# Conditioned transformer block: self-attention, cross-attention and GELU MLP over 16 batches

A Trainium2 kernel in raw Bass, and a series of changes to it. Each change is traced through the code, then its result is given.

The kernel runs in phases (conditioning, weight splitting, self-attention, cross-attention, MLP), and in each phase every engine has its own instruction stream ordered against the others only by counted semaphores. `bodies` pipelines the batches: in the attention phases one body attends for batch `b`, prepares the keys and values of `b.plus(1)`, finishes `b.plus(-1)`, and in the cross phase normalizes the context of `b.plus(2)`. Each cross body walks 16 head steps, in which PE writes scores to `sc_ps`, DVE takes the row maximum, ACT exponentiates, PE transposes and multiplies by `vt`, and DVE normalizes into `ou`, which the Pool stores. The fills listed in `FILL` pass one at a time through the single PSUM bank `pj_ps`, and `bank_free` makes PE wait for the DVE read of the fill before. The layer-norm chain runs DVE statistics, Pool inverse deviation, DVE negative mean and ACT in-place update of `c_in`, linked by `mvs`, `rstd`, `nmr` and `chat`.

## The inputs

The reference program's inputs, by name, type and shape:

~~~text
x: float32 [16, 224, 512]
cond_1024: float32 [16, 512]
ctx_1024: float32 [16, 750, 512]
L0_xcond_W_mod: float32 [512, 3072]
L0_xcond_b_mod: float32 [3072]
L0_xcond_W_qkv: float32 [512, 1536]
L0_xcond_b_qkv: float32 [1536]
L0_xcond_W_proj: float32 [512, 512]
L0_xcond_b_proj: float32 [512]
L0_xcond_W_qc: float32 [512, 512]
L0_xcond_b_qc: float32 [512]
L0_xcond_W_kvc: float32 [512, 1024]
L0_xcond_b_kvc: float32 [1024]
L0_xcond_W_cproj: float32 [512, 512]
L0_xcond_b_cproj: float32 [512]
L0_xcond_W_mlp1: float32 [512, 2048]
L0_xcond_b_mlp1: float32 [2048]
L0_xcond_W_mlp2: float32 [2048, 512]
L0_xcond_b_mlp2: float32 [512]
~~~

## The kernel

This version passes the check below. Parts that the changes do not touch are left out, as marked.

~~~python
from contextlib import ExitStack
import concourse.bass as bass
from concourse import mybir
ALU = mybir.AluOpType
ACT = mybir.ActivationFunctionType
F32 = mybir.dt.float32
F32R = mybir.dt.float32r
AX_X = mybir.AxisListType.X
P = 128
B, N, H = 16, 224, 512
S = 750
NH, HD = 16, 32
MLP = 4 * H
KC = H // P
HPG = P // HD
QT, QN = 2, N // 2
ST, SN = 6, S // 6
SHALF = (376, S - 376)
TERMS = 3
SCALE = float(HD) ** -0.5
EPS = 1e-6
SHIFT_A, SCALE_A, GATE_A, SHIFT_M, SCALE_M, GATE_M = range(6)
# ... lines 23 to 26 left out
    def plus(self, d):
        return Batch(self.c + d, self.i)
    def index(self):
        return self.i * 2 + self.c
    def n(self, per, k):
        return self.i * (2 * per) + (self.c * per + k)
    def pair(self, per, k=0):
        return self.i * per + ((self.c // 2) * per + k)
def wait(eng, sem, value):
    if not (isinstance(value, int) and value <= 0):
        eng.wait_ge(sem, value)
# ... lines 38 to 41 left out
def alloc(nc, ctx, phase):
    def sb(name, shape, dt=F32):
        return ctx.enter_context(nc.sbuf_tensor(f"{phase}_{name}", shape, dt))
    def ps(name, shape=(P, 512)):
        return ctx.enter_context(nc.psum_tensor(f"{phase}_{name}", list(shape), F32))
    sems = []
    def sem(name):
        sems.append(nc.alloc_semaphore(f"{phase}_{name}"))
        return sems[-1]
# ... lines 51 to 61 left out
        def _(pool):
            pool.memset(ident[:], 0.0)
            pool.memset(select[:], 1.0)
            pool.memset(neg_half[:], -0.5)
            pool.memset(eps[:], EPS).then_inc(filled, 1)
            pool.wait_ge(filled, 1)
            pool.affine_select(out=ident[:], in_=ident[:], compare_op=ALU.not_equal, fill=1.0, base=0,
                               pattern=[[-1, P]], channel_multiplier=1)
            pool.affine_select(out=select[:], in_=select[:], compare_op=ALU.is_ge, fill=0.0, base=0,
                               pattern=[[1, P]], channel_multiplier=-HD).then_inc(shaped, 1)
            pool.wait_ge(shaped, 1)
            pool.affine_select(out=select[:], in_=select[:], compare_op=ALU.is_ge, fill=0.0, base=HD - 1,
                               pattern=[[-1, P]], channel_multiplier=HD).then_inc(shaped, 1)
            pool.wait_ge(shaped, 2)
def condition_phase(nc, cond_t, w_mod, b_mod, gates, mod_t, ident):
    NM = 6 * H
    with ExitStack() as ctx:
# ... lines 79 to 94 left out
        ORDER = [SHIFT_A, SCALE_A, SHIFT_M, SCALE_M, GATE_A, GATE_M]
        block = ctx.enter_context(nc.Block())
        @block.sync
        def _(sp):
            sp.dma_start(c_in[:], cond_t).then_inc(cond_in, 16)
            sp.dma_start(bm[:], b_mod.rearrange("(a n) -> a n", a=1).broadcast_to([B, NM])).then_inc(bm_in, 16)
            for m in ORDER:
                sp.dma_start(wm[:, m], w_mod[:, m * H:(m + 1) * H].rearrange("(k p) n -> p k n", p=P)).then_inc(wm_in[m], 16)
            sp.wait_ge(rows_done, 6)
            for n, m in enumerate((GATE_A, GATE_M)):
                sp.dma_start(gates[n], rows[:, m * H:(m + 1) * H]).then_inc(gates_out, 16)
            sp.wait_ge(gates_out, 32)
        @block.scalar
        def _(act):
            act.wait_ge(cond_in, 16)
            act.activation(c_exp[:], c_in[:], ACT.Exp, scale=-1.0).then_inc(exp_done, 1)
        @block.vector
        def _(dve):
            dve.wait_ge(exp_done, 1)
            dve.tensor_scalar(c_den[:], c_exp[:], 1.0, None, ALU.add).then_inc(den_done, 1)
            dve.wait_ge(den_done, 1)
            dve.reciprocal(c_inv[:], c_den[:]).then_inc(inv_done, 1)
            dve.wait_ge(inv_done, 1)
            dve.tensor_tensor(c_silu[:], c_in[:], c_inv[:], ALU.mult).then_inc(silu_done, 1)
            dve.wait_ge(bm_in, 16)
            for n, m in enumerate(ORDER):
                dve.wait_ge(acc_done, n + 1)
                at = slice(m * H, (m + 1) * H)
                one = 1.0 if m in (SCALE_A, SCALE_M) else 0.0
                dve.scalar_tensor_tensor(out=rows[:, at], in0=acc[m][0:B, :], scalar=one, in1=bm[:, at],
                                         op0=ALU.add, op1=ALU.add).then_inc(rows_done, 1)
            dve.wait_ge(cols_done, 1)
            dve.tensor_copy(mod_t[:], cols[:, 0:4 * KC * B].rearrange("p (m b) -> p m b", b=B)).then_inc(mod_done, 1)
            dve.wait_ge(mod_done, 1)
        @block.tensor
        def _(pe):
            pe.wait_ge(silu_done, 1)
            for m in ORDER:
                pe.wait_ge(wm_in[m], 16)
                for k in range(KC):
                    last = pe.matmul(acc[m][0:B, :], c_silu[:, k], wm[:, m, k], start=k == 0, stop=k == KC - 1)
                last.then_inc(acc_done, 1)
            pe.wait_ge(rows_done, 4)
            for n, m in enumerate((SHIFT_A, SCALE_A, SHIFT_M, SCALE_M)):
                for k in range(KC):
                    at = (n * KC + k) * B
                    last = pe.transpose(cols[:, at:at + B], rows[:, m * H + k * P:m * H + (k + 1) * P], ident[0:B, 0:B])
            last.then_inc(cols_done, 1)
def split_weights(nc, phase, parts):
    RING = 4
# ... lines 145 to 157 left out
        def _(sp):
            for t, item in enumerate(items):
                src, _, _, st, _ = views(item, t % RING)
                wait(sp, low_done, t - RING + 1)
                sp.dma_start(st, src).then_inc(w_in[t % RING], 16)
        @block.scalar
        def _(act):
            for t, item in enumerate(items):
                _, hi, _, st, f = views(item, t % RING)
                act.wait_ge(w_in[t % RING], 16 * (t // RING + 1))
                act.activation(hi, st, ACT.Identity, scale=f).then_inc(high_done, 1)
        @block.vector
        def _(dve):
            for t, item in enumerate(items):
                _, hi, lo, st, f = views(item, t % RING)
                dve.wait_ge(high_done, t + 1)
                dve.scalar_tensor_tensor(out=lo, in0=st, scalar=f, in1=hi.bitcast(F32), op0=ALU.mult,
                                         op1=ALU.subtract).then_inc(low_done, 1)
# ... lines 176 to 181 left out
        def _(sp):
            for dst, src in pairs:
                sp.dma_start(dst, src).then_inc(small_in, 16)
            sp.wait_ge(small_in, 16 * len(pairs))
def self_phase(nc, x, w_qkv, b_qkv_t, w_proj, b_proj, w_qc, b_qc_t, gates, x1, qc, mod_t, ident, select, neg_half, eps):
    with ExitStack() as ctx:
# ... lines 188 to 245 left out
        STACK = 16 * HPG * TERMS
        block = ctx.enter_context(nc.Block())
        def bodies(eng, body):
            body(Batch(0), True, True, False)
            body(Batch(1), True, True, True)
            with eng.Fori(0, (B - 4) // 2) as i:
                body(Batch(2, i), True, True, True)
                body(Batch(3, i), True, True, True)
            body(Batch(B - 2), True, True, True)
            body(Batch(B - 1), True, False, True)
            body(Batch(B), False, False, True)
# ... lines 257 to 323 left out
            def score(b, h):
                if h == 0:
                    pe.wait_ge(k_stacked[b.par], b.pair(STACK, STACK))
                    pe.wait_ge(q_stacked[b.par], b.pair(STACK, STACK))
                wait(pe, exped, b.n(NH, h - 1))
                g, j = h // HPG, h % HPG
                for t in range(QT):
                    last = pe.matmul(sc_ps[h % 2][0:QN, t * N:(t + 1) * N], qst[:, b.par, j, g, t * QN:(t + 1) * QN],
                                     kst[:, b.par, j, g, :], start=True, stop=True)
                last.then_inc(scored, 1)
# ... lines 334 to 434 left out
        def _(dve):
            def stats(b, src, ready, value, st, mv, s_stats, s_mv):
                for t in range(QT):
                    dve.wait_ge(ready, value(t))
                    last = dve.bn_stats(st[:, t], src[:, t])
                last.then_inc(s_stats, 1)
                dve.wait_ge(s_stats, b.n(1, 1))
                dve.memset(turn[:], 0.0)
                for t in range(QT):
                    last = dve.bn_aggr(mv[:, t], st[:, t])
                last.then_inc(s_mv, 1)
            def neg_mean(b, mv, rs, nm, s_rstd, s_nmr):
                dve.wait_ge(s_rstd, b.n(1, 1))
                dve.scalar_tensor_tensor(out=nm[:], in0=mv[:, :, 0], scalar=-1.0, in1=rs[:], op0=ALU.mult, op1=ALU.mult).then_inc(s_nmr, 1)
            def modulate(b):
                wait(dve, xT_l, b.n(1, 0))
# ... lines 451 to 456 left out
                last.then_inc(xT_v, 1)
            def lows(b, c, high, low, bias, first_chunk):
                dve.wait_ge(high, b.n(2, c + 1))
                for m in range(2):
                    last = dve.scalar_tensor_tensor(out=nat[1][:, 2 * c + m], in0=pj_ps[c][:, m * N:(m + 1) * N],
                                                    scalar=bias[:, first_chunk + m:first_chunk + m + 1],
                                                    in1=nat[0][:, 2 * c + m].bitcast(F32), op0=ALU.add, op1=ALU.subtract)
                last.then_inc(low, 1)
            def add_bias(b, t):
                dve.wait_ge(proj_ps, b.n(2, t + 1))
                wait(dve, x1_out, b.n(32, 0))
                dve.tensor_tensor(y[:, t], pj_ps[t][0:QN, :], bproj[:], ALU.add).then_inc(proj_done, 1)
            def low_o(b):
                for g in range(KC):
# ... lines 471 to 473 left out
            def low_y(b):
                for c in range(2):
                    dve.wait_ge(yT_h, b.n(2, c + 1))
                    dve.tensor_tensor(yT[1][:, 2 * c:2 * c + 2], pj_ps[c][:, 0:2 * N].rearrange("p (m n) -> p m n", m=2),
                                      yT[0][:, 2 * c:2 * c + 2].bitcast(F32), ALU.subtract).then_inc(yT_l, 1)
            def row_max(b, h):
                dve.wait_ge(scored, b.n(NH, h + 1))
                wait(dve, exped, b.n(NH, h - 1))
                dve.tensor_reduce(nmax[:, h % 2], sc_ps[h % 2][0:QN, 0:QT * N].rearrange("p (t k) -> p t k", t=QT), AX_X, ALU.max,
                                  negate=True).then_inc(maxed, 1)
            def copy_p(b, h):
                dve.wait_ge(pT_ps, b.n(NH, h + 1))
                if h % HPG == 0:
                    wait(dve, pv_done, b.n(KC, h // HPG))
                dve.tensor_copy(prT[:, h % HPG], tr_ps[h % 2][0:QN, 0:QT * N].rearrange("p (k t) -> p k t", k=QT)).then_inc(pT_done, 1)
            def invert(b, g):
                dve.wait_ge(exped, b.n(NH, HPG * g + HPG))
                wait(dve, rT_ps, b.n(KC, g))
                dve.reciprocal(rinv[:], rsum[:, g % 2]).then_inc(inverted, 1)
            def normalize(b, g):
                dve.wait_ge(rb_done, b.n(KC, g + 1))
                dve.wait_ge(pv_done, b.n(KC, g + 1))
                if g == 0:
                    wait(dve, oT_l, b.n(KC, 0))
                dve.tensor_tensor(ou[:, g], o_ps[:, 0:N], rb[:], ALU.mult).then_inc(o_done, 1)
# ... lines 499 to 549 left out
        def _(act):
            def apply_ln(b, src, dst, rs, nm, s_nmr, s_out):
                act.wait_ge(s_nmr, b.n(1, 1))
                for t in range(QT):
                    last = act.activation(dst[:, t], src[:, t], ACT.Identity, bias=nm[:, t:t + 1], scale=rs[:, t:t + 1])
                last.then_inc(s_out, 1)
            def high_x(b):
                act.wait_ge(xT_v, b.n(1, 1))
                wait(act, v_ps, b.n(2, 0))
                act.copy(xT[0][:], xv[:]).then_inc(xT_h, 1)
            def highs(b, c, ready, high, bias, first_chunk):
                act.wait_ge(ready, b.n(2, c + 1))
                for m in range(2):
                    last = act.activation(nat[0][:, 2 * c + m], pj_ps[c][:, m * N:(m + 1) * N], ACT.Identity,
                                          bias=bias[:, first_chunk + m:first_chunk + m + 1])
                last.then_inc(high, 1)
            def copy_v(b, t):
                act.wait_ge(v_ps, b.n(2, t + 1))
                wait(act, pv_done, b.n(KC, -KC))
                act.copy(vt[:, b.par, t], pj_ps[t][0:QN, :]).then_inc(v_done, 1)
            def exps(b, h):
                act.wait_ge(maxed, b.n(NH, h + 1))
                wait(act, pT_ps, b.n(NH, h - 1))
                if h % HPG == 0:
                    wait(act, inverted, b.n(KC, h // HPG - 1))
                for t in range(QT):
                    last = act.activation(pr[:, h % 2, t], sc_ps[h % 2][0:QN, t * N:(t + 1) * N], ACT.Exp,
                                          bias=nmax[:, h % 2, t:t + 1], accum_out=rsum[:, (h // HPG) % 2, h % HPG, t:t + 1])
                last.then_inc(exped, 1)
            def copy_rT(b, g):
                act.wait_ge(rT_ps, b.n(KC, g + 1))
                wait(act, rb_ps, b.n(KC, g))
                act.copy(rT[:], r_ps[0:HPG, 0:N]).then_inc(rT_done, 1)
            def copy_rb(b, g):
                act.wait_ge(rb_ps, b.n(KC, g + 1))
                wait(act, o_done, b.n(KC, g))
                act.copy(rb[:], r_ps[:, 0:N]).then_inc(rb_done, 1)
            def highs_o(b):
                wait(act, c_ps, b.n(2, 0))
                for g in range(KC):
                    act.wait_ge(o_done, b.n(KC, g + 1))
                    act.activation(yT[0][:, g], ou[:, g], ACT.Identity, bias=bqkv[:, 2 * KC + g:2 * KC + g + 1]).then_inc(oT_h, 1)
            def highs_y(b):
                act.wait_ge(proj_ps, b.n(2, 2))
                for c in range(2):
                    act.wait_ge(yT_ps, b.n(2, c + 1))
                    act.copy(yT[0][:, 2 * c:2 * c + 2], pj_ps[c][:, 0:2 * N].rearrange("p (m n) -> p m n", m=2)).then_inc(yT_h, 1)
            def body(b, att, nxt, prv):
                a, z = b.plus(1), b.plus(-1)
                for h in range(NH):
# ... lines 600 to 615 left out
                    if nxt and h in (4, 5):
                        if h == 4:
                            act.wait_ge(q_stacked[b.par], b.pair(STACK, STACK))
                            wait(act, qc_out, z.n(32, 0))
                        highs(a, h - 4, k_ps, k_h, bqkv, KC + 2 * (h - 4))
                    if nxt and h in (9, 10):
                        if h == 9:
                            act.wait_ge(k_stacked[a.par], a.pair(STACK, STACK))
                        highs(a, h - 9, q_ps, q_h, bqs, 2 * (h - 9))
                    if prv and h == 10:
# ... lines 626 to 628 left out
                    if prv and h in (14, 15):
                        if nxt and h == 14:
                            act.wait_ge(q_stacked[a.par], a.pair(STACK, STACK))
                        if not nxt and h == 14:
                            act.wait_ge(qc_out, z.n(32, 0))
# ... lines 634 to 650 left out
        def _(pool):
            def rstd(b, mv, ve, rs, s_mv, s_ve, s_rstd):
                pool.wait_ge(s_mv, b.n(1, 1))
                pool.tensor_tensor(ve[:], mv[:, :, 1], eps[0:QN, 0:QT], ALU.add).then_inc(s_ve, 1)
                pool.wait_ge(s_ve, b.n(1, 1))
                pool.tensor_tensor(rs[:], ve[:], neg_half[0:QN, 0:QT], ALU.pow).then_inc(s_rstd, 1)
            def low_x(b):
                pool.wait_ge(xT_h, b.n(1, 1))
# ... lines 659 to 680 left out
def cross_phase(nc, ctx_in_dram, w_kvc, b_kvc_t, qc, o_dram, ident, select, neg_half, eps):
    with ExitStack() as ctx:
# ... lines 683 to 693 left out
        pr = sb("pr", [QN, 2, QT, S])
        prT = sb("prT", [SN, HPG, ST, N])
        ou = sb("ou", [P, 2, N])
        nmax = sb("nmax", [QN, 2, QT])
        rsum = sb("rsum", [QN, 2, HPG, QT])
        rinv = sb("rinv", [QN, HPG, QT])
        rT = sb("rT", [HPG, N])
        rb = sb("rb", [P, N])
        st = sb("st", [SN, ST, 6])
        turn = sb("turn", [1, 1])
        mv = sb("mv", [SN, ST, 2])
        ve, rs, nm = sb("ve", [SN, ST]), sb("rs", [SN, ST]), sb("nm", [SN, ST])
        sc_ps = [ps(f"sc_ps{i}", (P, 1024)) for i in range(QT)]
        tr_ps = [ps(f"tr_ps{i}") for i in range(2)]
        pj_ps = ps("pj_ps")
        or_ps = ps("or_ps")
        SC0 = 512 - SHALF[0]
        R0 = 256
        c_loaded, stats_done, mvs, vareps, rstd, nmr, chat = (sem(s) for s in ("c_loaded", "stats_done", "mvs", "vareps", "rstd", "nmr", "chat"))
        cT_ps, cT_h, cT_l = sem("cT_ps"), sem("cT_h"), sem("cT_l")
        k_ps, k_h, k_l = sem("k_ps"), sem("k_h"), sem("k_l")
        v_ps, v_done = sem("v_ps"), sem("v_done")
        k_stacked = [sem(f"k_stacked{g}") for g in range(KC)]
        q_stacked = [sem(f"q_stacked{g}") for g in range(KC)]
        scored_t = [sem(f"scored_t{t}") for t in range(QT)]
        maxed, exped, pT_ps = sem("maxed"), sem("exped"), sem("pT_ps")
        pT_dve, pT_act = sem("pT_dve"), sem("pT_act")
        pv_done, inverted, rT_ps, rT_done, rb_ps, rb_done, o_done = (sem(s) for s in ("pv_done", "inverted", "rT_ps", "rT_done", "rb_ps", "rb_done", "o_done"))
        o_out = [sem(f"o_out{i}") for i in range(2)]
        STACK, QSTACK = 16 * HPG * TERMS, 16 * TERMS
        HALVES = ((0, SHALF[0]), (SHALF[0], SHALF[1]))
        FILL = [[("c", 0), ("c", 1)], [("c", 2), ("c", 3)], [("c", 4), ("c", 5)], [("v", 0)],
                [("k", 0, 0)], [("k", 0, 1)], [("v", 1)], [("k", 1, 0)], [("k", 1, 1)], [("k", 2, 0)],
                [("k", 2, 1), ("v", 2)], [("v", 3)], [("k", 3, 0)], [("k", 3, 1)], [("v", 4)], [("v", 5)]]
        ORDER = [f for step in FILL for f in step]
        block = ctx.enter_context(nc.Block())
        def bodies(eng, body):
            body(Batch(0), True, True, False)
            body(Batch(1), True, True, True)
            with eng.Fori(0, (B - 4) // 2) as i:
                body(Batch(2, i), True, True, True)
                body(Batch(3, i), True, True, True)
            body(Batch(B - 2), True, True, True)
            body(Batch(B - 1), True, False, True)
            body(Batch(B), False, False, True)
        def bank_free(eng, b, fill):
            at = ORDER.index(fill)
            if at == 0:
                wait(eng, v_done, b.n(ST, 0))
                return
            kind, *where = ORDER[at - 1]
            if kind == "c":
                eng.wait_ge(cT_l, b.n(ST, where[0] + 1))
            elif kind == "k":
                eng.wait_ge(k_l, b.n(2 * KC, 2 * where[0] + where[1] + 1))
            else:
                eng.wait_ge(v_done, b.n(ST, where[0] + 1))
        def far(b):
            return not (isinstance(b.i, int) and b.c > B - 3)
        @block.sync
        def _(sp):
            def load_c(b):
                wait(sp, cT_ps, b.n(ST, 0))
                sp.dma_start(c_in[:], ctx_in_dram[bass.ds(b.index(), 1)].rearrange("a (t p) n -> p (a t) n", p=SN)).then_inc(c_loaded, 16)
            def load_q(b, g):
                wait(sp, scored_t[QT - 1], b.n(NH, HPG * (g + 1) - NH))
# ... lines 760 to 769 left out
            def body(b, att, nxt, prv):
                a = b.plus(1)
                if far(b):
                    load_c(b.plus(2))
                for g in range(KC):
                    if nxt:
                        load_q(a, g)
                        stack_k(a, g)
            load_c(Batch(0))
            load_c(Batch(1))
            for g in range(KC):
                load_q(Batch(0), g)
            for g in range(KC):
                stack_k(Batch(0), g)
            bodies(sp, body)
        @block.tensor
        def _(pe):
            def fill_(b, fill):
                bank_free(pe, b, fill)
                kind, *where = fill
                if kind == "c":
                    t, = where
                    pe.wait_ge(chat, b.n(ST, t + 1))
                    for k in range(KC):
                        last = pe.transpose(pj_ps[:, k * SN:(k + 1) * SN], c_in[:, t, k * P:(k + 1) * P], ident[0:SN, 0:SN])
                    last.then_inc(cT_ps, 1)
                elif kind == "k":
                    g, half = where
                    pe.wait_ge(cT_l, b.n(ST, ST))
                    c0, cn = HALVES[half]
                    for k in range(KC):
                        last = product(pe, pj_ps[:, 0:cn], tuple(w[:, k, g * P:(g + 1) * P] for w in wkv),
                                       tuple(c[:, k, c0:c0 + cn] for c in cT), k == 0, k == KC - 1)
                    last.then_inc(k_ps, 1)
                else:
                    t, = where
                    pe.wait_ge(cT_l, b.n(ST, ST))
                    for k in range(KC):
                        last = product(pe, pj_ps[0:SN, :], tuple(c[:, k, t * SN:(t + 1) * SN] for c in cT),
                                       tuple(w[:, k, H:2 * H] for w in wkv), k == 0, k == KC - 1)
                    last.then_inc(v_ps, 1)
            def score(b, h):
                g, j = h // HPG, h % HPG
                if j == 0:
                    pe.wait_ge(k_stacked[g], b.n(STACK, STACK))
                    pe.wait_ge(q_stacked[g], b.n(QSTACK, QSTACK))
                for t in range(QT):
                    wait(pe, exped, b.n(NH * QT, h * QT + t - 1))
                    for c0, cn in HALVES:
                        last = pe.matmul(sc_ps[t][0:QN, SC0 + c0:SC0 + c0 + cn], qst[:, g, j, t * QN:(t + 1) * QN],
                                         kst[:, g, j, c0:c0 + cn], start=True, stop=True)
                    last.then_inc(scored_t[t], 1)
# ... lines 822 to 835 left out
            def pv(b, g):
                pe.wait_ge(pT_dve, b.n(NH, HPG * (g + 1)))
                pe.wait_ge(pT_act, b.n(2 * NH, 2 * HPG * (g + 1)))
                if g == 0:
                    pe.wait_ge(v_done, b.n(ST, ST))
                wait(pe, o_done, b.n(KC, g))
                for kt in range(ST):
                    for j in range(HPG):
                        ch = g * P + j * HD
                        last = pe.matmul(or_ps[HD * j:HD * j + HD, 0:N], vt[:, b.par, kt, ch:ch + HD], prT[:, j, kt],
                                         start=kt == 0, stop=kt == ST - 1)
                last.then_inc(pv_done, 1)
                pe.wait_ge(inverted, b.n(KC, g + 1))
                for t in range(QT):
# ... lines 850 to 854 left out
            def body(b, att, nxt, prv):
                a, z = b.plus(1), b.plus(-1)
                for h in range(NH):
                    if h == 1 and prv:
                        pv(z, KC - 1)
                    if h % HPG == 1 and h > 1 and att:
                        pv(b, h // HPG - 1)
                    for c in range(ST // 2):
                        if c == 2 and nxt:
                            fill_(a, FILL[h][0])
                        if h > 0 and att:
                            trans_p(b, h - 1, c)
                        if h == 0 and prv:
                            trans_p(z, NH - 1, c)
                    if nxt and len(FILL[h]) > 1:
                        fill_(a, FILL[h][1])
                    if h == 2 and prv:
                        spread(z, KC - 1)
                    if h % HPG == 2 and h > 2 and att:
                        spread(b, h // HPG - 1)
                    if h < NH - 1 and att:
                        score(b, h + 1)
                    if h == NH - 1 and nxt:
                        score(a, 0)
            for f in ORDER:
                fill_(Batch(0), f)
            score(Batch(0), 0)
            bodies(pe, body)
        @block.vector
        def _(dve):
            def stats(b, t):
                if t == 0:
                    dve.wait_ge(c_loaded, b.n(16, 16))
                dve.bn_stats(st[:, t], c_in[:, t]).then_inc(stats_done, 1)
            def aggregate(b, half):
                at = range(3 * half, 3 * half + 3)
                dve.wait_ge(stats_done, b.n(ST, 3 * half + 3))
                dve.memset(turn[:], 0.0)
                for t in at:
                    last = dve.bn_aggr(mv[:, t], st[:, t])
                last.then_inc(mvs, 1)
            def neg_mean(b, half):
                dve.wait_ge(rstd, b.n(2, half + 1))
                at = slice(3 * half, 3 * half + 3)
                dve.scalar_tensor_tensor(out=nm[:, at], in0=mv[:, at, 0], scalar=-1.0, in1=rs[:, at], op0=ALU.mult, op1=ALU.mult).then_inc(nmr, 1)
            def low(b, fill):
                kind, *where = fill
                if kind == "c":
                    t, = where
                    dve.wait_ge(cT_h, b.n(ST, t + 1))
                    at = slice(t * SN, (t + 1) * SN)
                    dve.tensor_tensor(cT[1][:, :, at], pj_ps[:, 0:KC * SN].rearrange("p (k n) -> p k n", k=KC),
                                      cT[0][:, :, at].bitcast(F32), ALU.subtract).then_inc(cT_l, 1)
                if kind == "k":
                    g, half = where
                    c0, cn = HALVES[half]
                    dve.wait_ge(k_h, b.n(2 * KC, 2 * g + half + 1))
                    dve.scalar_tensor_tensor(out=nat[1][:, g % 2, c0:c0 + cn], in0=pj_ps[:, 0:cn], scalar=bkv[:, g:g + 1],
                                             in1=nat[0][:, g % 2, c0:c0 + cn].bitcast(F32), op0=ALU.add, op1=ALU.subtract).then_inc(k_l, 1)
                if kind == "v":
                    t, = where
                    dve.wait_ge(v_ps, b.n(ST, t + 1))
                    wait(dve, pv_done, b.n(KC, -KC))
                    dve.tensor_copy(vt[:, b.par, t], pj_ps[0:SN, :]).then_inc(v_done, 1)
            def row_max(b, h, t):
                dve.wait_ge(scored_t[t], b.n(NH, h + 1))
                wait(dve, exped, b.n(NH * QT, (h - 2) * QT + t + 1))
                dve.tensor_reduce(nmax[:, h % 2, t:t + 1], sc_ps[t][0:QN, SC0:SC0 + S], AX_X, ALU.max, negate=True).then_inc(maxed, 1)
            def copy_p(b, h):
                dve.wait_ge(pT_ps, b.n(3 * NH, 3 * h + 1))
                if h % HPG == 0:
                    wait(dve, pv_done, b.n(KC, h // HPG))
                dve.tensor_copy(prT[:, h % HPG, 0:2], tr_ps[3 * h % 2][0:SN, 0:2 * N].rearrange("p (k t) -> p k t", k=2)).then_inc(pT_dve, 1)
            def invert(b, g):
                dve.wait_ge(exped, b.n(NH * QT, HPG * QT * (g + 1)))
                wait(dve, rT_ps, b.n(KC, g))
                dve.reciprocal(rinv[:], rsum[:, g % 2]).then_inc(inverted, 1)
            def normalize(b, g):
                dve.wait_ge(rb_done, b.n(KC, g + 1))
                wait(dve, o_out[g % 2], b.n(32, 16 * (g // 2)))
                dve.tensor_tensor(ou[:, g % 2], or_ps[:, 0:N], rb[:], ALU.mult).then_inc(o_done, 1)
            def body(b, att, nxt, prv):
                a, z = b.plus(1), b.plus(-1)
                for h in range(NH):
                    if h == 0 and prv:
                        invert(z, KC - 1)
                    if h % HPG == 0 and h > 0 and att:
                        invert(b, h // HPG - 1)
                    if h > 0 and att:
                        copy_p(b, h - 1)
                    if h == 0 and prv:
                        copy_p(z, NH - 1)
                    if nxt:
                        low(a, FILL[h][0])
                    if nxt and len(FILL[h]) > 1:
                        low(a, FILL[h][1])
                    for t in range(QT):
                        if h < NH - 1 and att:
                            row_max(b, h + 1, t)
                        if h == NH - 1 and nxt:
                            row_max(a, 0, t)
                    if h == 3 and prv:
                        normalize(z, KC - 1)
                    if h % HPG == 3 and h > 3 and att:
                        normalize(b, h // HPG - 1)
                    if far(b) and 3 <= h < 3 + ST:
                        stats(b.plus(2), h - 3)
                    if far(b) and h in (6, 9):
                        aggregate(b.plus(2), h // 3 - 2)
                    if far(b) and h in (7, 10):
                        neg_mean(b.plus(2), h // 3 - 2)
            def norm(b):
                for t in range(ST):
                    stats(b, t)
                for half in range(2):
                    aggregate(b, half)
                    neg_mean(b, half)
            norm(Batch(0))
            for f in ORDER:
                low(Batch(0), f)
            norm(Batch(1))
            for t in range(QT):
                row_max(Batch(0), 0, t)
            bodies(dve, body)
        @block.scalar
        def _(act):
            def apply_ln(b, t):
                if t % 3 == 0:
                    act.wait_ge(nmr, b.n(2, t // 3 + 1))
                act.activation(c_in[:, t], c_in[:, t], ACT.Identity, bias=nm[:, t:t + 1], scale=rs[:, t:t + 1]).then_inc(chat, 1)
            def high(b, fill):
                kind, *where = fill
                if kind == "c":
                    t, = where
                    act.wait_ge(cT_ps, b.n(ST, t + 1))
                    if t == 0:
                        wait(act, v_ps, b.n(ST, 0))
                        wait(act, k_ps, b.n(2 * KC, 0))
                    act.copy(cT[0][:, :, t * SN:(t + 1) * SN], pj_ps[:, 0:KC * SN].rearrange("p (k n) -> p k n", k=KC)).then_inc(cT_h, 1)
                elif kind == "k":
                    g, half = where
                    c0, cn = HALVES[half]
                    act.wait_ge(k_ps, b.n(2 * KC, 2 * g + half + 1))
                    if half == 0:
                        if g >= 2:
                            act.wait_ge(k_stacked[g - 2], b.n(STACK, STACK))
                        else:
                            wait(act, k_stacked[g + 2], b.n(STACK, 0))
                    act.activation(nat[0][:, g % 2, c0:c0 + cn], pj_ps[:, 0:cn], ACT.Identity, bias=bkv[:, g:g + 1]).then_inc(k_h, 1)
            def exps(b, h):
                wait(act, pT_ps, b.n(3 * NH, 3 * (h - 1)))
                if h % HPG == 0:
                    wait(act, inverted, b.n(KC, h // HPG - 1))
                for t in range(QT):
                    act.wait_ge(maxed, b.n(NH * QT, h * QT + t + 1))
                    act.activation(pr[:, h % 2, t], sc_ps[t][0:QN, SC0:SC0 + S], ACT.Exp, bias=nmax[:, h % 2, t:t + 1],
                                   accum_out=rsum[:, (h // HPG) % 2, h % HPG, t:t + 1]).then_inc(exped, 1)
            def copy_p(b, h, c):
                act.wait_ge(pT_ps, b.n(3 * NH, 3 * h + c + 1))
                if h % HPG == 0 and c == 1:
                    wait(act, pv_done, b.n(KC, h // HPG))
                act.copy(prT[:, h % HPG, 2 * c:2 * c + 2], tr_ps[(3 * h + c) % 2][0:SN, 0:2 * N].rearrange("p (k t) -> p k t", k=2)).then_inc(pT_act, 1)
            def copy_rT(b, g):
                act.wait_ge(rT_ps, b.n(KC, g + 1))
                wait(act, rb_ps, b.n(KC, g))
                act.copy(rT[:], or_ps[0:HPG, R0:R0 + N]).then_inc(rT_done, 1)
            def copy_rb(b, g):
                act.wait_ge(rb_ps, b.n(KC, g + 1))
                wait(act, o_done, b.n(KC, g))
                act.copy(rb[:], or_ps[:, R0:R0 + N]).then_inc(rb_done, 1)
            def body(b, att, nxt, prv):
                a, z = b.plus(1), b.plus(-1)
                for h in range(NH):
# ... lines 1028 to 1030 left out
                        if h > 0 and att:
                            copy_p(b, h - 1, c)
                        if h == 0 and prv:
                            copy_p(z, NH - 1, c)
                    if h == 1 and prv:
                        copy_rT(z, KC - 1)
                    if h % HPG == 1 and h > 1 and att:
                        copy_rT(b, h // HPG - 1)
                    if h == 2 and prv:
                        copy_rb(z, KC - 1)
                    if h % HPG == 2 and h > 2 and att:
                        copy_rb(b, h // HPG - 1)
                    if nxt and len(FILL[h]) > 1:
                        high(a, FILL[h][1])
                    if h < NH - 1 and att:
                        exps(b, h + 1)
                    if h == NH - 1 and nxt:
                        exps(a, 0)
                    if far(b) and 8 <= h < 8 + ST:
                        apply_ln(b.plus(2), h - 8)
            for t in range(ST):
                apply_ln(Batch(0), t)
            for f in ORDER:
                high(Batch(0), f)
            for t in range(ST):
                apply_ln(Batch(1), t)
            exps(Batch(0), 0)
            bodies(act, body)
        @block.gpsimd
        def _(pool):
            def inverse_std(b, half):
                at = slice(3 * half, 3 * half + 3)
                pool.wait_ge(mvs, b.n(2, half + 1))
                pool.tensor_tensor(ve[:, at], mv[:, at, 1], eps[0:SN, 0:3], ALU.add).then_inc(vareps, 1)
                pool.wait_ge(vareps, b.n(2, half + 1))
                pool.tensor_tensor(rs[:, at], ve[:, at], neg_half[0:SN, 0:3], ALU.pow).then_inc(rstd, 1)
            def store(b, g):
                pool.wait_ge(o_done, b.n(KC, g + 1))
                pool.dma_start(o_dram[bass.ds(b.index(), 1), g * P:(g + 1) * P].rearrange("a p t -> p (a t)"), ou[:, g % 2]).then_inc(o_out[g % 2], 16)
            def body(b, att, nxt, prv):
                z = b.plus(-1)
                if prv:
                    store(z, KC - 1)
                if far(b):
                    inverse_std(b.plus(2), 0)
                if att:
                    store(b, 0)
                if far(b):
                    inverse_std(b.plus(2), 1)
                if att:
                    store(b, 1)
                    store(b, 2)
            for b in (Batch(0), Batch(1)):
                for half in range(2):
                    inverse_std(b, half)
            bodies(pool, body)
            for i in range(2):
                pool.wait_ge(o_out[i], 32 * B)
def mlp_phase(nc, x1, o_dram, b_vc_t, w_cproj, b_cproj, w_mlp1, b_mlp1_t, w_mlp2, b_mlp2, gates, out, mod_t, ident, neg_half, eps):
    MC = MLP // P
    PAIRS = MC // 2
    GR = 3
    with ExitStack() as ctx:
# ... lines 1094 to 1127 left out
        def bodies(eng, body):
            body(Batch(0), True, True, False)
            body(Batch(1), True, True, True)
            with eng.Fori(0, (B - 4) // 2) as i:
                body(Batch(2, i), True, True, True)
                body(Batch(3, i), True, True, True)
            body(Batch(B - 2), True, True, True)
            body(Batch(B - 1), True, False, True)
            body(Batch(B), False, False, True)
# ... lines 1137 to 1149 left out
            def body(b, att, nxt, prv):
                if prv:
                    finish(b.plus(-1))
                if nxt and not (isinstance(b.i, int) and b.c == B - 2):
                    load(b.plus(2))
# ... lines 1155 to 1214 left out
        def _(dve):
# ... lines 1216 to 1220 left out
            def residual(b, t):
                dve.wait_ge(cp_ps, b.n(2, t + 1))
                wait(dve, summed, b.n(2, -2))
                dve.tensor_tensor(x2[:, b.par, t], c_ps[t][0:QN, :], bcp[:], ALU.add).then_inc(cp_done, 1)
            def stats(b):
                for t in range(QT):
                    dve.wait_ge(x2_done, b.n(2, t + 1))
                    last = dve.bn_stats(st[:, t], x2[:, b.par, t])
                last.then_inc(stats_done, 1)
                dve.wait_ge(stats_done, b.n(1, 1))
                dve.memset(turn[:], 0.0)
                for t in range(QT):
                    last = dve.bn_aggr(mv[:, t], st[:, t])
                last.then_inc(mvs, 1)
            def neg_mean(b):
                dve.wait_ge(rstd, b.n(1, 1))
                dve.scalar_tensor_tensor(out=nm[:], in0=mv[:, :, 0], scalar=-1.0, in1=rs[:], op0=ALU.mult, op1=ALU.mult).then_inc(nmr, 1)
            def modulate(b):
                wait(dve, xT_l, b.n(1, 0))
# ... lines 1240 to 1283 left out
        def _(act):
            def high_o(b):
                act.wait_ge(o_loaded, b.n(16, 16))
                wait(act, cp_ps, b.n(2, 0))
                for g in range(KC):
                    act.activation(oT[0][:, g], o_in[:, g], ACT.Identity, bias=bv[:, g:g + 1]).then_inc(oT_h, 1)
            def apply_ln(b):
                act.wait_ge(nmr, b.n(1, 1))
                for t in range(QT):
                    last = act.activation(x_in[:, t], x2[:, b.par, t], ACT.Identity, bias=nm[:, t:t + 1], scale=rs[:, t:t + 1])
                last.then_inc(xhat, 1)
            def high_x(b):
                act.wait_ge(xT_v, b.n(1, 1))
                wait(act, h_mm, b.n(PAIRS, 0))
                act.copy(xT[0][:], xv[:]).then_inc(xT_h, 1)
            def gelu(b, p):
                act.wait_ge(h_mm, b.n(PAIRS, p + 1))
# ... lines 1301 to 1322 left out
        def _(pool):
            def add_x1(b, t):
                pool.wait_ge(cp_done, b.n(2, t + 1))
                if t == 0:
                    pool.wait_ge(x_loaded, b.n(16, 16))
                pool.tensor_tensor(x2[:, b.par, t], x2[:, b.par, t], x_in[:, t], ALU.add).then_inc(x2_done, 1)
            def inverse_std(b):
                pool.wait_ge(mvs, b.n(1, 1))
                pool.tensor_tensor(ve[:], mv[:, :, 1], eps[0:QN, 0:QT], ALU.add).then_inc(vareps, 1)
                pool.wait_ge(vareps, b.n(1, 1))
                pool.tensor_tensor(rs[:], ve[:], neg_half[0:QN, 0:QT], ALU.pow).then_inc(rstd, 1)
            def low_x(b):
                pool.wait_ge(xT_h, b.n(1, 1))
# ... lines 1336 to 1348 left out
            def body(b, att, nxt, prv):
                if prv:
                    for t in range(QT):
                        gated_sum(b.plus(-1), t)
                if nxt:
                    front(b.plus(1))
            front(Batch(0))
            bodies(pool, body)
def build(nc, x, context, cond_t, w_mod, b_mod, w_qkv, b_qkv_t, w_proj, b_proj, w_qc, b_qc_t, w_kvc, b_kvc_t,
          w_cproj, b_cproj, w_mlp1, b_mlp1_t, w_mlp2, b_mlp2, out):
    x1 = nc.dram_tensor("x1", (B, N, H), F32, kind="Internal").ap()
    qc = nc.dram_tensor("qc", (B, 2, H, N), F32, kind="Internal").ap()
    o_cross = nc.dram_tensor("o_cross", (B, H, N), F32, kind="Internal").ap()
    gates = nc.dram_tensor("gates", (2, B, H), F32, kind="Internal").ap()
# ... lines 1363 to 1374 left out
def kernel(x, cond_1024, ctx_1024, **weights):
# ... lines 1376 to 1390 left out
    aps = {name[3:]: nc.dram_tensor(name, a.shape, F32, kind="ExternalInput").ap() for name, a in arrays.items()}
    out = nc.dram_tensor("out", (B, N, H), F32, kind="ExternalOutput").ap()
# ... lines 1393 to 1396 left out
~~~

## The check

Each version is built for the chip and then run in the instruction-level simulator with its race detector on. The run must end, and the outputs must be finite and agree with the reference within bounds. A version can fail by a data race (a PSUM bank conflict among them), a semaphore race, a deadlock, NaN or inf, wrong values, a read of memory that it has not written, or a refusal by the build. The simulator fills memory that was never written with NaN and refuses most reads of bytes that still belong to an earlier tile.

## Change 1, to the kernel above

~~~diff
--- before.py
+++ after.py
@@ -723,9 +723,10 @@
         STACK, QSTACK = 16 * HPG * TERMS, 16 * TERMS
         HALVES = ((0, SHALF[0]), (SHALF[0], SHALF[1]))
         FILL = [[("c", 0), ("c", 1)], [("c", 2), ("c", 3)], [("c", 4), ("c", 5)], [("v", 0)],
-                [("k", 0, 0)], [("k", 0, 1)], [("v", 1)], [("k", 1, 0)], [("k", 1, 1)], [("k", 2, 0)],
-                [("k", 2, 1), ("v", 2)], [("v", 3)], [("k", 3, 0)], [("k", 3, 1)], [("v", 4)], [("v", 5)]]
+                [("k", 0, 0)], [("k", 0, 1)], [("v", 1)], [("k", 1, 0)], [("k", 1, 1)], [("k", 2, 0), ("v", 2)],
+                [("k", 2, 1)], [("v", 3)], [("k", 3, 0)], [("k", 3, 1)], [("v", 4)], [("v", 5)]]
         ORDER = [f for step in FILL for f in step]
+        BY_ACT = 1
         block = ctx.enter_context(nc.Block())
         def bodies(eng, body):
             body(Batch(0), True, True, False)
@@ -789,7 +790,7 @@
                 kind, *where = fill
                 if kind == "c":
                     t, = where
-                    pe.wait_ge(chat, b.n(ST, t + 1))
+                    pe.wait_ge(chat, b.n(2, t // 3 + 1))
                     for k in range(KC):
                         last = pe.transpose(pj_ps[:, k * SN:(k + 1) * SN], c_in[:, t, k * P:(k + 1) * P], ident[0:SN, 0:SN])
                     last.then_inc(cT_ps, 1)
~~~

The change moves the `("v", 2)` fill from step 10 to step 9, adds an unused `BY_ACT`, and makes the PE's `chat` wait count two per batch. Two things are to be checked: whether the increments `apply_ln` gives `chat` match that count, so each transpose reads a normalized `c_in[:, t]`, and whether `bank_free` under the new `ORDER` still waits for the last reader of `pj_ps`.

Each of the six `apply_ln` calls per batch ends in `.then_inc(chat, 1)`, so Batch(0) alone takes `chat` to 6. The PE wait `b.n(2, t // 3 + 1)` asks for 3 at Batch(1), t = 0. Batch(0) is still safe: `bank_free` holds `("c", 1)` for a `cT_l` that follows ACT's first `high`, and ACT issues that after all six `apply_ln` calls.

For Batch(1), PE reaches `fill_(a, FILL[h][0])` at h = 0 of the first body with `chat` already at 6. `bank_free` there asks only for `v_done` of 6, which DVE completes before it begins `norm(Batch(1))`. ACT's `apply_ln(Batch(1), 0)` waits for `nmr` of 3 out of that `norm`. The transpose can therefore read raw `c_in[:, 0]`, and nothing orders ACT's in-place write of `c_in` against that read.

In the new `ORDER`, `("v", 2)` waits for `k_l` of 5 and `("k", 2, 1)` for `v_done` of 3. DVE's `low`, the last reader of `pj_ps`, gives both, so this place holds. The PE read and the ACT write of `c_in` are a data race.

Verdict: it fails with a data race.

Result: the version failed with a data race.

~~~text
RaceCondition: Single-core race (core 0)
WRITE(cross_c_in) without proper synchronization with prior op READ(cross_c_in) which is PE instruction #5805, but this WRITE is only synchronized with PE instructions through #5800.
Prior Instruction I-6737 :  PE Matmult wait:S[cross_chat]>=3 out=[dt.float32@cross_pj_ps_set:[[512, 128], [1, 125]]] in=[dt.float32@shared_ident_set:[[128, 125], [1, 125]], dt.float32@cross_c_in_set:[[3072, 125], [1, 128]]] start_tensor_calc=True stop_tensor_calc=True is_transpose=True tile_size=(128, 128) tile_position=(0, 0) 
[cut]
~~~

## Change 2, to the kernel above

~~~diff
--- before.py
+++ after.py
@@ -789,7 +789,7 @@
                 kind, *where = fill
                 if kind == "c":
                     t, = where
-                    pe.wait_ge(chat, b.n(ST, t + 1))
+                    pe.wait_ge(chat, b.n(2, t // 3 + 1))
                     for k in range(KC):
                         last = pe.transpose(pj_ps[:, k * SN:(k + 1) * SN], c_in[:, t, k * P:(k + 1) * P], ident[0:SN, 0:SN])
                     last.then_inc(cT_ps, 1)
@@ -866,8 +866,6 @@
                             trans_p(b, h - 1, c)
                         if h == 0 and prv:
                             trans_p(z, NH - 1, c)
-                    if nxt and len(FILL[h]) > 1:
-                        fill_(a, FILL[h][1])
                     if h == 2 and prv:
                         spread(z, KC - 1)
                     if h % HPG == 2 and h > 2 and att:
@@ -876,19 +874,22 @@
                         score(b, h + 1)
                     if h == NH - 1 and nxt:
                         score(a, 0)
+                    if nxt and len(FILL[h]) > 1:
+                        fill_(a, FILL[h][1])
             for f in ORDER:
                 fill_(Batch(0), f)
             score(Batch(0), 0)
             bodies(pe, body)
         @block.vector
         def _(dve):
-            def stats(b, t):
-                if t == 0:
+            def stats(b, half):
+                if half == 0:
                     dve.wait_ge(c_loaded, b.n(16, 16))
-                dve.bn_stats(st[:, t], c_in[:, t]).then_inc(stats_done, 1)
-            def aggregate(b, half):
                 at = range(3 * half, 3 * half + 3)
-                dve.wait_ge(stats_done, b.n(ST, 3 * half + 3))
+                for t in at:
+                    last = dve.bn_stats(st[:, t], c_in[:, t])
+                last.then_inc(stats_done, 1)
+                dve.wait_ge(stats_done, b.n(2, half + 1))
                 dve.memset(turn[:], 0.0)
                 for t in at:
                     last = dve.bn_aggr(mv[:, t], st[:, t])
@@ -946,42 +947,39 @@
                         copy_p(z, NH - 1)
                     if nxt:
                         low(a, FILL[h][0])
-                    if nxt and len(FILL[h]) > 1:
-                        low(a, FILL[h][1])
                     for t in range(QT):
                         if h < NH - 1 and att:
                             row_max(b, h + 1, t)
                         if h == NH - 1 and nxt:
                             row_max(a, 0, t)
+                    if nxt and len(FILL[h]) > 1:
+                        low(a, FILL[h][1])
                     if h == 3 and prv:
                         normalize(z, KC - 1)
                     if h % HPG == 3 and h > 3 and att:
                         normalize(b, h // HPG - 1)
-                    if far(b) and 3 <= h < 3 + ST:
-                        stats(b.plus(2), h - 3)
-                    if far(b) and h in (6, 9):
-                        aggregate(b.plus(2), h // 3 - 2)
-                    if far(b) and h in (7, 10):
-                        neg_mean(b.plus(2), h // 3 - 2)
-            def norm(b):
-                for t in range(ST):
-                    stats(b, t)
-                for half in range(2):
-                    aggregate(b, half)
-                    neg_mean(b, half)
-            norm(Batch(0))
+                    if far(b) and h in (8, 11):
+                        stats(b.plus(2), 0 if h == 8 else 1)
+                    if far(b) and h in (9, 12):
+                        neg_mean(b.plus(2), 0 if h == 9 else 1)
+            for half in range(2):
+                stats(Batch(0), half)
+                neg_mean(Batch(0), half)
             for f in ORDER:
                 low(Batch(0), f)
-            norm(Batch(1))
+            for half in range(2):
+                stats(Batch(1), half)
+                neg_mean(Batch(1), half)
             for t in range(QT):
                 row_max(Batch(0), 0, t)
             bodies(dve, body)
         @block.scalar
         def _(act):
-            def apply_ln(b, t):
-                if t % 3 == 0:
-                    act.wait_ge(nmr, b.n(2, t // 3 + 1))
-                act.activation(c_in[:, t], c_in[:, t], ACT.Identity, bias=nm[:, t:t + 1], scale=rs[:, t:t + 1]).then_inc(chat, 1)
+            def apply_ln(b, half):
+                act.wait_ge(nmr, b.n(2, half + 1))
+                for t in range(3 * half, 3 * half + 3):
+                    last = act.activation(c_in[:, t], c_in[:, t], ACT.Identity, bias=nm[:, t:t + 1], scale=rs[:, t:t + 1])
+                last.then_inc(chat, 1)
             def high(b, fill):
                 kind, *where = fill
                 if kind == "c":
@@ -1040,20 +1038,20 @@
                         copy_rb(z, KC - 1)
                     if h % HPG == 2 and h > 2 and att:
                         copy_rb(b, h // HPG - 1)
-                    if nxt and len(FILL[h]) > 1:
-                        high(a, FILL[h][1])
                     if h < NH - 1 and att:
                         exps(b, h + 1)
                     if h == NH - 1 and nxt:
                         exps(a, 0)
-                    if far(b) and 8 <= h < 8 + ST:
-                        apply_ln(b.plus(2), h - 8)
-            for t in range(ST):
-                apply_ln(Batch(0), t)
+                    if nxt and len(FILL[h]) > 1:
+                        high(a, FILL[h][1])
+                    if far(b) and h in (10, 13):
+                        apply_ln(b.plus(2), 0 if h == 10 else 1)
+            for half in range(2):
+                apply_ln(Batch(0), half)
             for f in ORDER:
                 high(Batch(0), f)
-            for t in range(ST):
-                apply_ln(Batch(1), t)
+            for half in range(2):
+                apply_ln(Batch(1), half)
             exps(Batch(0), 0)
             bodies(act, body)
         @block.gpsimd
@@ -1071,14 +1069,15 @@
                 z = b.plus(-1)
                 if prv:
                     store(z, KC - 1)
+                if att:
+                    store(b, 0)
                 if far(b):
                     inverse_std(b.plus(2), 0)
                 if att:
-                    store(b, 0)
+                    store(b, 1)
                 if far(b):
                     inverse_std(b.plus(2), 1)
                 if att:
-                    store(b, 1)
                     store(b, 2)
             for b in (Batch(0), Batch(1)):
                 for half in range(2):
~~~

The change groups the cross phase's normalization by halves, moves each step's second fill behind `score`, `row_max` and `exps`, and reorders the Pool's stores. Two things are to be checked: whether the Pool's `o_done` waits and the DVE's `rstd` waits can all be met in the new order, and whether PE, ACT and DVE still take `pj_ps` fills in one order without waiting in a cycle.

`normalize(b, g)` stays at h = 7, 11 and 15 for g = 0, 1, 2; `stats` now stands at h = 8 and 11, `neg_mean` at 9 and 12. In the first body `store(b, 0)` takes `o_done` of 1 from h = 7, then `inverse_std` takes `mvs` of 5 from h = 8 and gives the `rstd` of 5 awaited at h = 9. `store(b, 1)` takes `o_done` of 2 from h = 11, where `normalize` precedes `stats`; `mvs` of 6 follows, and `rstd` of 6 is there for h = 12. Each Pool wait for `o_done` or `mvs` ahead of an `rstd` is met by an earlier DVE line. ACT's `apply_ln` at h = 10 and 13 takes the `nmr` given at h = 9 and 12, and `chat` rises twice per batch, as PE's `b.n(2, t // 3 + 1)` counts.

Each step's second fill now follows `score` on PE, `row_max` on DVE and `exps` on ACT. Those three feed one another in that order without needing the second fill. The second fill then waits in `bank_free` for the first fill's `low`, which DVE runs before `row_max`. PE fills, ACT's `high` and DVE's `low` follow `ORDER` on every engine, so no wait points backwards.

Verdict: it passes the check.

Result: the version passed the check.

## Change 3, on top of change 2

~~~diff
--- before.py
+++ after.py
@@ -723,9 +723,10 @@
         STACK, QSTACK = 16 * HPG * TERMS, 16 * TERMS
         HALVES = ((0, SHALF[0]), (SHALF[0], SHALF[1]))
         FILL = [[("c", 0), ("c", 1)], [("c", 2), ("c", 3)], [("c", 4), ("c", 5)], [("v", 0)],
-                [("k", 0, 0)], [("k", 0, 1)], [("v", 1)], [("k", 1, 0)], [("k", 1, 1)], [("k", 2, 0)],
-                [("k", 2, 1), ("v", 2)], [("v", 3)], [("k", 3, 0)], [("k", 3, 1)], [("v", 4)], [("v", 5)]]
+                [("k", 0, 0)], [("k", 0, 1)], [("v", 1)], [("k", 1, 0)], [("k", 1, 1)], [("k", 2, 0), ("v", 2)],
+                [("k", 2, 1)], [("v", 3)], [("k", 3, 0)], [("k", 3, 1)], [("v", 4)], [("v", 5)]]
         ORDER = [f for step in FILL for f in step]
+        BY_ACT = 1
         block = ctx.enter_context(nc.Block())
         def bodies(eng, body):
             body(Batch(0), True, True, False)
~~~

The change moves the `("v", 2)` fill from step 10 to step 9, ahead of `("k", 2, 1)`, and adds a constant `BY_ACT` that nothing shown reads. Two things are to be checked: whether `bank_free` waits for the last reader of `pj_ps` at each reordered fill, and whether PE, ACT and DVE can run the fills of steps 9 and 10 without waiting in a cycle.

`bank_free` looks up `ORDER[at - 1]`, so it follows the new list. `("v", 2)` now stands behind `("k", 2, 0)` and waits for `k_l` of 5 within the batch; `("k", 2, 1)` stands behind `("v", 2)` and waits for `v_done` of 3; `("v", 3)` stands behind `("k", 2, 1)` and waits for `k_l` of 6. DVE's `low` gives all of these. It reads a "k" fill after `k_h`, hence after ACT's read, and it alone reads a "v" fill, since `high` has branches for "c" and "k" only. The v and k fills keep their own sequences, so every count still names the right fill.

In step 9, PE fills `("k", 2, 0)`, runs `score(b, 10)`, then fills `("v", 2)`. DVE runs `low` for the first, `row_max(b, 10, t)`, then `low` for `("v", 2)`, whose `pv_done` wait covers batch `b.plus(-1)`; PE issued its last `pv` at h = 1. In step 10, PE's `("k", 2, 1)` needs that step 9 `v_done` and the sixth `cT_l`, given at step 2. Every wait points to an earlier place in the same order, so no cycle forms, and nothing printed reads `BY_ACT`.

Verdict: it passes the check.

Result: the version passed the check.
